# A change to a kernel

A Trainium2 kernel in Tile for eight cores. Each change is traced through the code before it is run; then its result is given, and at the end why.

## The inputs

From the reference program:

~~~python
kernel_name = 'mk_flamingo_gated_d1_seqx_r8_8a1ce5'
~~~

The reference program's inputs, by name, type and shape, before any split over the cores:

~~~text
x: bfloat16 [128, 64, 128]
ctx_1024: bfloat16 [128, 64, 128]
g_xattn: bfloat16 [1]
g_ffn: bfloat16 [1]
L0_xattn_Wq: bfloat16 [128, 128]
L0_xattn_Wk: bfloat16 [128, 128]
L0_xattn_Wv: bfloat16 [128, 128]
L0_xattn_Wp: bfloat16 [128, 128]
L0_xattn_bp: bfloat16 [128]
L0_ffn_gate_kernel: bfloat16 [128, 8]
L0_ffn_w0_kernel: bfloat16 [8, 128, 256]
L0_ffn_w1_kernel: bfloat16 [8, 128, 256]
L0_ffn_wo_kernel: bfloat16 [8, 256, 128]
~~~

## The kernel

This version passes the check below. Parts that the changes do not touch are left out, as marked.

~~~python
import numpy as np
import ml_dtypes
from concourse import mybir
F32 = mybir.dt.float32
BF16 = mybir.dt.bfloat16
AF = mybir.ActivationFunctionType
OP = mybir.AluOpType
AX = mybir.AxisListType
NE = 8
def input_shard_spec():
    eight = ("core_a", "core_b", "hbm")
    return {"x": (eight, None, None), "ctx_1024": (eight, None, None)}
def _consts():
    pos = np.arange(64, dtype=np.float64)
    theta = 1.0 / 10000.0 ** (2.0 * np.arange(64) / 128.0)
    ang = pos[:, None] * theta[None, :]
    c = np.repeat(np.cos(ang), 2, axis=1)
    s = np.repeat(np.sin(ang), 2, axis=1)
    s[:, 0::2] *= -1.0
    feat = np.stack([c.T, s.T], axis=1).reshape(128, 128)
    tok = np.tile(np.stack([c, s], axis=1).reshape(64, 256), (2, 1))
    mask = np.zeros((128, 4, 64))
    for p in range(128):
        mask[p, (p % 32) // 8, :] = 1.0
    mask = np.ascontiguousarray(mask.reshape(128, 256).astype(ml_dtypes.bfloat16)).view(np.float32)
    f32 = np.concatenate([mask, feat, tok], axis=1).astype(np.float32)
    sel = np.zeros((128, 8, 128))
    for n in range(8):
        sel[n, n, :] = 1.0
    eye = np.eye(128)
    cen = (eye - 1.0 / 128.0).astype(ml_dtypes.bfloat16)
    return eye.astype(ml_dtypes.bfloat16), cen, sel.reshape(128, 1024).astype(ml_dtypes.bfloat16), f32
BIAS = (18500, 14700, 3000, 900)
ABIAS = (5900, 1500, 5100, 5800)
PBIAS = (27000, -900, 2700, 24600)
VBIAS = (10400, 2500, 3600, 2800)
WARM = 1.6
FILL = 0.0
RATE = 1.0
OWED = 200
CREDIT = 600
FILL_TO = 8000
KP = (0, 1, 2)
VP = (0, 1, 2, 3)
PB = {(0, 3), (0, 4), (0, 6), (0, 7), (1, 1), (1, 2), (1, 3), (2, 1), (2, 4), (2, 5), (2, 6), (3, 3)}
ENGINES = ("PE", "ACT", "DVE", "POOL", "SP")
LIMIT = {"s": 3, "a": 2, "b": 2, "o": 1, "gl": 4, "prod": 4, "xs": 3, "h1s": 3}
SAB = ("s", "a", "b")
class _Plan:
    def __init__(self):
        self.ops, self.writer, self.readers, self.kind, self.release = [], {}, {}, {}, {}
        self.bias, self.now_bias, self.warm, self.cols = [], 0, WARM, []
    def val(self, name, *kinds):
        self.kind[name] = kinds
    def at(self, name, t):
        self.release[name] = t
    def op(self, engines, fn, r=(), w=(), lat=0, heavy=0, cols=None):
        self.bias.append(self.now_bias)
        k = len(self.ops)
        engines = dict(engines)
        self.cols.append(cols if cols is not None else 1.2 * engines.get("PE", 0))
        if self.warm and "PE" in engines:
            engines["PE"] = int(engines["PE"] / self.warm)
        self.ops.append((engines, fn, tuple(r), tuple(w), lat, heavy))
        for n in r:
            self.readers.setdefault(n, []).append(k)
        for n in w:
            self.writer.setdefault(n, []).append(k)
    @staticmethod
    def gap(a, b):
        if a == b:
            return 0 if a == "PE" else 60
        return 205 if a == "PE" else 155
    def run(self, noise=None):
        n = len(self.ops)
        preds = [set() for _ in range(n)]
# ... lines 77 to 102 left out
        live, frees = set(), []
        wait = [len(p) for p in preds]
        ready = []
        def arrive(k):
            t = max([self.release.get(x, 0) for x in self.ops[k][2]], default=0)
            ready.append((k, t))
# ... lines 109 to 165 left out
        return starts
    def emit(self, starts, filler, until):
        last, owed = 0, 0.0
        for t, k, e in starts:
            if e == "PE" and t < until:
                owed += RATE * (t - last)
                n = max(0, int((t - last) / 66 + FILL) if t > 6000 else int((t - last - 60) / 130))
                n = max(n, int((owed - OWED) / 128)) if t > 6000 else n
                filler(n)
                owed -= 128 * n
            self.ops[k][1](e)
            if e == "PE":
                c = self.ops[k][0][e]
                owed = max(owed + RATE * c - self.cols[k], -CREDIT)
                last = t + c
def kernel(tc, ins, outs):
    nc = tc.nc
    out = outs[0]
    eye_np, cen_np, sel_np, f32_np = _consts()
    c_eye = nc.inline_tensor(eye_np, name="c_eye")
    c_cen = nc.inline_tensor(cen_np, name="c_cen")
    c_sel = nc.inline_tensor(sel_np, name="c_sel")
    c_f32 = nc.inline_tensor(f32_np, name="c_f32")
    NF = f32_np.shape[1]
    xv = ins["x"][:, :, :].flatten_outer_dims().rearrange("(h g p i) e -> h p g (i e)", h=2, g=2, i=2)
    cv = ins["ctx_1024"][:, :, :].flatten_outer_dims().rearrange("(h g p i) e -> h p g (i e)", h=2, g=2, i=2)
    with (
        tc.sbuf_pool(name="const", bufs=1) as cp,
        tc.sbuf_pool(name="act", bufs=1) as ap_,
        tc.sbuf_pool(name="work", bufs=4) as wk,
        tc.psum_pool(name="ps_s", bufs=3) as pss,
        tc.psum_pool(name="ps_a", bufs=2) as psa,
        tc.psum_pool(name="ps_b", bufs=2) as psb,
        tc.psum_pool(name="ps_o", bufs=1) as pso,
    ):
        x_in = [cp.tile([128, 4, 128], BF16, name=f"x_in{h}") for h in range(2)]
        ctx_in = [cp.tile([128, 4, 128], BF16, name=f"ctx_in{h}") for h in range(2)]
        ident = cp.tile([128, 128], BF16, name="ident")
        cen = cp.tile([128, 128], BF16, name="cen")
        sel8 = cp.tile([128, 8, 128], BF16, name="sel8")
        cf = cp.tile([128, NF], F32, name="cf")
        wload = [cp.tile([128, 128], BF16, name=f"wload{i}") for i in range(4)]
        gsc = cp.tile([128, 2], BF16, name="gsc")
        bpl = cp.tile([1, 128], BF16, name="bpl")
        gate = cp.tile([128, 8], BF16, name="gate")
        w0 = cp.tile([128, 8, 256], BF16, name="w0")
        w1 = cp.tile([128, 8, 256], BF16, name="w1")
        wo = cp.tile([128, 8, 2, 128], BF16, name="wo")
        gi = lambda t: t[:].rearrange("p (g i) e -> p g (i e)", i=2)
        nc.sync.dma_start(out=gi(x_in[0]), in_=xv[0])
        nc.scalar.dma_start(out=gi(ctx_in[0]), in_=cv[0])
        nc.sync.dma_start(out=ident[:], in_=c_eye[:, :])
        nc.scalar.dma_start(out=wload[1][:], in_=ins["L0_xattn_Wk"][:, :])
        nc.sync.dma_start(out=wload[0][:], in_=ins["L0_xattn_Wq"][:, :])
        nc.scalar.dma_start(out=cf[:, 0:256], in_=c_f32[:, 0:256])
        nc.sync.dma_start(out=wload[2][:], in_=ins["L0_xattn_Wv"][:, :])
        nc.scalar.preload_act_table_set("exp_and_others")
        nc.sync.dma_start(out=cf[:, 256:512], in_=c_f32[:, 256:512])
        nc.sync.dma_start(out=gi(ctx_in[1]), in_=cv[1])
        nc.sync.dma_start(out=gi(x_in[1]), in_=xv[1])
        nc.sync.dma_start(out=gsc[:, 0:1], in_=ins["g_xattn"][:].unsqueeze(0).to_broadcast([128, 1]))
        nc.sync.dma_start(out=gsc[:, 1:2], in_=ins["g_ffn"][:].unsqueeze(0).to_broadcast([128, 1]))
        nc.sync.dma_start(out=wload[3][:], in_=ins["L0_xattn_Wp"][:, :])
        nc.sync.dma_start(out=gate[:], in_=ins["L0_ffn_gate_kernel"][:, :])
        nc.sync.dma_start(out=cen[:], in_=c_cen[:, :])
        nc.sync.dma_start(out=bpl[:], in_=ins["L0_xattn_bp"][:].unsqueeze(0))
        nc.sync.dma_start(out=sel8[:].rearrange("p n m -> p (n m)"), in_=c_sel[:, :])
        nc.sync.dma_start(out=w0[:], in_=ins["L0_ffn_w0_kernel"][:, :, :].rearrange("n e h -> e n h"))
        nc.sync.dma_start(out=w1[:], in_=ins["L0_ffn_w1_kernel"][:, :, :].rearrange("n e h -> e n h"))
        nc.sync.dma_start(
            out=wo[:].rearrange("p n c e -> p n (c e)"),
            in_=ins["L0_ffn_wo_kernel"][:, :, :].rearrange("n (p c) e -> p n (c e)", c=2))
# ... lines 238 to 240 left out
        ones1 = cp.tile([2, 128], BF16, name="ones1")
        mhalf = cp.tile([128, 4], F32, name="mhalf")
        vflat = [ap_.tile([128, 576], BF16, name=f"vblk{h}") for h in range(4)]
        vblk = [v[:].rearrange("p (a b c d) -> p a b c d", a=2, b=16, c=2) for v in vflat]
        th = cp.tile([128, 2], F32, name="th")
        thh = cp.tile([128, 1], F32, name="thh")
        Q4 = range(4)
        qt = lambda nm, shp, dt: [ap_.tile(shp, dt, name=f"{nm}{q}") for q in Q4]
        xT = qt("xT", [128, 256], BF16)
        xn = qt("xn", [128, 2, 128], BF16)
        xnT = qt("xnT", [128, 2, 128], BF16)
        qT = qt("qT", [128, 256], BF16)
        ctxT = qt("ctxT", [128, 256], BF16)
        kk = qt("kk", [128, 2, 256], BF16)
        vv = qt("vv", [128, 2, 2, 128], BF16)
        vvs = qt("vvs", [128, 2, 2, 128], BF16)
        kks = qt("kks", [128, 2, 256], BF16)
        qexp = qt("qexp", [128, 4, 4, 64], BF16)
        kT = qt("kT", [128, 256], BF16)
        pts = [[ap_.tile([128, 2, 2, 4, 64], BF16, name=f"pt{q}_{g}") for g in range(2)] for q in Q4]
        rec_all = ap_.tile([128, 4, 16, 2], F32, name="rec")
        rec = [rec_all[:, q] for q in Q4]
        okay = [ap_.tile([128, 128], BF16, name=f"okay{i}") for i in range(2)]
        pay = [ap_.tile([128, 256 + 2 * (q == 0)], BF16, name=f"pay{q}") for q in Q4]
        res = [t[:, 0:256].rearrange("p (i e) -> p i e", i=2) for t in pay]
        every = [ap_.tile([128, 8, 256 + 2 * (q == 0)], BF16, name=f"every{q}") for q in Q4]
        again = qt("again", [128, 8, 256], BF16)
        onec = cp.tile([128, 1], BF16, name="onec")
        cnt = ap_.tile([1, 1], F32, name="cnt")
        bad = ap_.tile([1, 1], mybir.dt.int32, name="bad")
        attn = qt("attn", [128, 2, 128], BF16)
        aT = qt("aT", [128, 256], BF16)
        x1 = qt("x1", [128, 2, 128], F32)
        x2 = qt("x2", [128, 2, 128], BF16)
        x2T = qt("x2T", [128, 256], BF16)
        wTr = qt("wTr", [128, 256], BF16)
        wB = qt("wB", [128, 8, 256], BF16)
        st1, st2 = qt("st1", [128, 2, 6], F32), qt("st2", [128, 2, 6], F32)
        mv1, mv2 = qt("mv1", [128, 2, 2], F32), qt("mv2", [128, 2, 2], F32)
        ve1, ve2 = qt("ve1", [128, 2], F32), qt("ve2", [128, 2], F32)
        rs1, rs2 = qt("rs1", [128, 2], F32), qt("rs2", [128, 2], F32)
        top, ss = qt("top", [128, 2, 8], F32), qt("ss", [128, 2, 1], F32)
        uu, sel, tt = qt("uu", [128, 2, 8], F32), qt("sel", [128, 2, 8], F32), qt("tt", [128, 2, 8], F32)
        ww = qt("ww", [128, 2, 128], BF16)
        wd = [nc.dram_tensor(f"wd{q}", [8, 256], BF16) for q in Q4]
        wall = [cp.tile([128, 128], BF16, name=f"wall{i}") for i in range(3)]
        wallv = cp.tile([128, 256], BF16, name="wallv")
        gcc = cp.tile([128, 2, 8], BF16, name="gcc")
        gc_f = cp.tile([128, 8], F32, name="gc_f")
        wpg_f = cp.tile([128, 8], F32, name="wpg_f")
        wpr = cp.tile([128, 136], BF16, name="wpr")
        wpg_lo = cp.tile([128, 8], BF16, name="wpg_lo")
        idg = cp.tile([128, 136], BF16, name="idg")
        bpr = cp.tile([2, 136], BF16, name="bpr")
        bps = cp.tile([1, 128], BF16, name="bps")
        bpc = cp.tile([128, 2], BF16, name="bpc")
        bg = cp.tile([2, 8], F32, name="bg")
        plan = _Plan()
        EN_ = {"DVE": nc.vector, "POOL": nc.gpsimd}
        op, val, at = plan.op, plan.val, plan.at
        T = {}
        pools = {"s": pss, "a": psa, "b": psb, "o": pso}
        def bank(name, shape, dt):
            if name not in T:
                (k,) = plan.kind[name]
                T[name] = pools[k].tile(shape, dt, name=k)
            return T[name]
        def work(name, shape, dt):
            if name not in T:
                T[name] = wk.tile(shape, dt, name=plan.kind[name][0])
            return T[name]
        def copy(e, out, in_):
            if e == "ACT":
                return nc.scalar.copy(out, in_)
            return nc.vector.tensor_copy(out=out, in_=in_)
        def vset(q):
            nc.vector.memset(vflat[q][:].bitcast(F32), 0.0)
            for b in range(2):
                nc.vector.memset(vblk[q][64 * b : 64 * b + 64, :, :, b, 8:9], 1.0)
        sw = lambda a: a.rearrange("p (m t) -> p m t", t=2)
        xt = lambda src, q: [src[q // 2][:, 2 * (q % 2) + i, :] for i in range(2)]
        def transp(name, srcs):
            p = bank(name, [128, 2, 128], BF16)
            for i, s in enumerate(srcs):
                nc.tensor.transpose(p[0 : s.free_size(), i, :], s, ident[:])
        def wtr(i):
            nc.tensor.transpose(bank(f"ptw{i}", [128, 2, 128], BF16)[:, 0, :], wload[i][:], ident[:])
        for nm, t in (("inx01", 11020), ("ident", 11700), ("ctx01", 11600), ("Wk", 12050), ("Wq", 12300), ("cfa", 12800),
                      ("Wv", 13000), ("cfb", 13600), ("ctx23", 14000), ("inx23", 14400), ("g", 14800), ("Wp", 15300),
                      ("gate", 15600), ("cen", 16100), ("bpl", 16300), ("sel8", 16700), ("w0", 18600), ("w1", 20200), ("wo", 21800)):
            at(nm, t - 8700)
        xs_ = {0: "inx01", 1: "inx01", 2: "inx23", 3: "inx23"}
        cs_ = {0: "ctx01", 1: "ctx01", 2: "ctx23", 3: "ctx23"}
        for q in Q4:
            op({"DVE": 350}, lambda e, q=q: vset(q), w=[f"vset{q}"])
        def ev(name, n):
            return {"ACT": int(51 + 0.833 * n), "DVE": int(66 + 0.52 * n)}
        val("ptw0", "s", "a", "b"), val("ptw1", "s", "a", "b"), val("ptw2", "s", "a", "b"), val("ptw3", "s", "a", "b")
        op({"PE": 107}, lambda e: wtr(1), r=["Wk", "ident"], w=["ptw1"])
        def f(e):
            p = T["ptw1"][:, 0, :]
            copy(e, wall[1][:], p)
            for t in range(2):
                copy(e, sw(wall[2][:])[:, :, t], sw(p)[:, :, 1 - t])
        op({"ACT": 370, "DVE": 393}, f, r=["ptw1"], w=["wallk"])
        op({"PE": 107}, lambda e: wtr(0), r=["Wq", "ident"], w=["ptw0"])
        op(ev("", 128), lambda e: copy(e, wall[0][:], T["ptw0"][:, 0, :]), r=["ptw0"], w=["wallq"])
        op({"PE": 107}, lambda e: wtr(2), r=["Wv", "ident"], w=["ptw2"])
        def f(e):
            p = T["ptw2"][:, 0, :]
            copy(e, wallv[:, 0:128], p)
            for t in range(2):
                copy(e, sw(wallv[:, 128:256])[:, :, t], sw(p)[:, :, 1 - t])
        op({"ACT": 370, "DVE": 393}, f, r=["ptw2"], w=["wallv"])
        def f(e):
            nc.scalar.activation(th[:], gsc[:], AF.Tanh)
            nc.scalar.mul(thh[:], th[:, 1:2], 0.5)
        op({"ACT": 300}, f, r=["g"], w=["th"])
        op({"PE": 107}, lambda e: wtr(3), r=["Wp", "ident"], w=["ptw3"])
        def f(e):
            if e == "ACT":
                nc.scalar.mul(wpr[:, 0:128], T["ptw3"][:, 0, :], th[:, 0:1])
            else:
                nc.vector.tensor_scalar(out=wpr[:, 0:128], in0=T["ptw3"][:, 0, :], scalar1=th[:, 0:1], scalar2=None, op0=OP.mult)
        op({"ACT": 251, "DVE": 200}, f, r=["ptw3", "th"], w=["wpr"])
        val("pg", "s"), val("pg2", "s"), val("pb1", "s"), val("pb2", "s")
        op({"PE": 30}, lambda e: nc.tensor.matmul(bank("pg", [128, 8], F32)[:], lhsT=cen[:], rhs=gate[:], start=True, stop=True),
           r=["cen", "gate"], w=["pg"])
        def f(e):
            nc.vector.tensor_copy(out=gc_f[:], in_=T["pg"][:])
            nc.vector.tensor_copy(out=gcc[:, 0, :], in_=gc_f[:])
            nc.vector.tensor_tensor(out=gcc[:, 1, :], in0=gc_f[:], in1=gcc[:, 0, :], op=OP.subtract)
        op({"DVE": 480}, f, r=["pg"], w=["gcc"])
        def f(e):
            p = bank("pg2", [128, 8], F32)
            for r in range(2):
                nc.tensor.matmul(p[:], lhsT=wload[3][:], rhs=gcc[:, r, :], start=(r == 0), stop=(r == 1))
        op({"PE": 60}, f, r=["gcc", "Wp"], w=["pg2"])
        def f(e):
            nc.vector.tensor_scalar(out=wpg_f[:], in0=T["pg2"][:], scalar1=th[:, 0:1], scalar2=None, op0=OP.mult)
            nc.vector.tensor_copy(out=wpr[:, 128:136], in_=wpg_f[:])
            nc.vector.tensor_tensor(out=wpg_lo[:], in0=wpg_f[:], in1=wpr[:, 128:136], op=OP.subtract)
        op({"DVE": 540}, f, r=["pg2", "th"], w=["wpg"])
        def f(e):
            nc.gpsimd.tensor_copy(out=idg[:, 0:128], in_=ident[:])
            nc.gpsimd.tensor_copy(out=idg[:, 128:136], in_=gcc[:, 0, :])
        op({"POOL": 400}, f, r=["gcc", "ident"], w=["idg"])
        op({"DVE": 163}, lambda e: nc.vector.tensor_scalar(out=bps[:], in0=bpl[:], scalar1=th[0:1, 0:1], scalar2=None, op0=OP.mult),
           r=["bpl", "th"], w=["bps"])
        op({"PE": 90}, lambda e: nc.tensor.transpose(bank("pb1", [128, 128], BF16)[:, 0:1], bps[:], ident[0:1, 0:1]),
           r=["bps", "ident"], w=["pb1"])
        def f(e):
            nc.vector.memset(bpc[:], 0.0)
            nc.vector.memset(bpr[:], 0.0)
            nc.vector.memset(ones1[:], 1.0)
            nc.vector.tensor_copy(out=bpr[0:1, 0:128], in_=bps[:])
            nc.vector.tensor_copy(out=bpc[:, 0:1], in_=T["pb1"][:, 0:1])
        op({"DVE": 480}, f, r=["pb1", "bps"], w=["bpc"])
        def f(e):
            p = bank("pb2", [2, 8], F32)
            for r in range(2):
                nc.tensor.matmul(p[:], lhsT=bpc[:], rhs=gcc[:, r, :], start=(r == 0), stop=(r == 1))
        op({"PE": 30}, f, r=["bpc", "gcc"], w=["pb2"])
        def f(e):
            nc.vector.tensor_copy(out=bg[:], in_=T["pb2"][:])
            nc.vector.tensor_copy(out=bpr[0:1, 128:136], in_=bg[0:1, :])
        op({"DVE": 210}, f, r=["pb2"], w=["bpr"])
        def front(q):
            def f(e):
                if q == 0:
                    nc.vector.memset(mhalf[:], -0.5)
                x = xt(x_in, q)
                for j in range(2):
                    nc.vector.bn_stats(out=st1[q][:, j, :], in_=x[j])
                for j in range(2):
                    nc.vector.bn_aggr(out=mv1[q][:, j, :], in_=st1[q][:, j, :])
                nc.vector.tensor_scalar(out=ve1[q][:], in0=mv1[q][:, :, 1], scalar1=1e-5, scalar2=None, op0=OP.add)
            op({"DVE": 720}, f, r=[xs_[q]], w=[f"mv1{q}"])
            op({"POOL": 664}, lambda e: nc.gpsimd.tensor_tensor(out=rs1[q][:], in0=ve1[q][:], in1=mhalf[:, 0:2], op=OP.pow),
               r=[f"mv1{q}"], w=[f"rs1{q}"])
            def f(e):
                x = xt(x_in, q)
                for j in range(2):
                    EN_[e].tensor_scalar(
                        out=xn[q][:, j, :], in0=x[j], scalar1=mv1[q][:, j, 0:1], scalar2=rs1[q][:, j : j + 1],
                        op0=OP.subtract, op1=OP.mult)
# ... lines 427 to 431 left out
            op({"PE": 213}, lambda e: nc.tensor.matmul(
                bank(f"pq{q}", [128, 256], F32)[:], lhsT=wall[0][:], rhs=xnT[q][:].rearrange("e i p -> e p i"), start=True, stop=True),
               r=[f"xnT{q}", "wallq"], w=[f"pq{q}"])
            op({"ACT": 264, "DVE": 335}, lambda e: copy(e, qT[q][:], T[f"pq{q}"][:]), r=[f"pq{q}"], w=[f"qT{q}"])
            op({"DVE": 600}, lambda e: nc.vector.tensor_tensor(
                out=qexp[q][:], in0=qT[q][:].rearrange("p (b q) -> p b q", q=64).unsqueeze(2).to_broadcast([128, 4, 4, 64]),
                in1=msk.unsqueeze(1).to_broadcast([128, 4, 4, 64]), op=OP.mult), r=[f"qT{q}", "cfa"], w=[f"qexp{q}"])
# ... lines 439 to 443 left out
            def f(e):
                p = bank(f"pk{q}", [128, 2, 256], F32)
                for r in range(2):
                    nc.tensor.matmul(p[:, r, :], lhsT=wall[1 + r][:], rhs=ctxT[q][:], start=True, stop=True)
            op({"PE": 426}, f, r=[f"ctxT{q}", "wallk"], w=[f"pk{q}"])
            kv = lambda a: a[:].rearrange("p s (b q) -> p s b q", q=64)
            if q in KP:
                op({"ACT": 478}, lambda e: nc.scalar.copy(kks[q][:], T[f"pk{q}"][:]), r=[f"pk{q}"], w=[f"kks{q}"])
                op({"POOL": 1107}, lambda e: nc.gpsimd.tensor_tensor(
                    out=kv(kk[q]), in0=kv(kks[q]), in1=ctab.unsqueeze(2).to_broadcast([128, 2, 4, 64]), op=OP.mult),
                   r=[f"kks{q}", "cfa"], w=[f"kk{q}"])
            else:
                op({"DVE": 602}, lambda e: nc.vector.tensor_tensor(
                    out=kv(kk[q]), in0=kv(T[f"pk{q}"]), in1=ctab.unsqueeze(2).to_broadcast([128, 2, 4, 64]), op=OP.mult),
                   r=[f"pk{q}", "cfa"], w=[f"kk{q}"])
            op({"DVE": 202, "POOL": 623}, lambda e: (nc.vector if e == "DVE" else nc.gpsimd).tensor_tensor(
                out=kT[q][:], in0=kk[q][:, 0, :], in1=kk[q][:, 1, :], op=OP.add), r=[f"kk{q}"], w=[f"kT{q}"])
            val(f"pv{q}", *SAB)
            plan.now_bias = VBIAS[q]
            def f(e):
                p = bank(f"pv{q}", [128, 2, 256], F32)
                for t in range(2):
                    nc.tensor.matmul(p[:, t, :], lhsT=ctxT[q][:, 128 * t : 128 * t + 128], rhs=wallv[:], start=True, stop=True)
            op({"PE": 426}, f, r=[f"ctxT{q}", "wallv"], w=[f"pv{q}"])
            va = lambda a: a[:].rearrange("p t s f -> p t (s f)")
            if q in VP:
                op({"ACT": 478}, lambda e: nc.scalar.copy(va(vvs[q]), T[f"pv{q}"][:]), r=[f"pv{q}"], w=[f"vvs{q}"])
                op({"POOL": 1107}, lambda e: nc.gpsimd.tensor_tensor(
                    out=va(vv[q]), in0=va(vvs[q]), in1=vtab.unsqueeze(1).to_broadcast([128, 2, 256]), op=OP.mult),
                   r=[f"vvs{q}", "cfb"], w=[f"vv{q}"])
            else:
                op({"DVE": 602}, lambda e: nc.vector.tensor_tensor(
                    out=va(vv[q]), in0=T[f"pv{q}"][:], in1=vtab.unsqueeze(1).to_broadcast([128, 2, 256]), op=OP.mult),
                   r=[f"pv{q}", "cfb"], w=[f"vv{q}"])
            for b in range(2):
                ps = slice(64 * b, 64 * b + 64)
                op({"DVE": 202, "POOL": 623}, lambda e, b=b, ps=ps: (nc.vector if e == "DVE" else nc.gpsimd).tensor_tensor(
                    out=vblk[q][ps, :, :, b, 0:8],
                    in0=vv[q][ps, :, 0, :].rearrange("p t (h d) -> p t h d", d=8),
                    in1=vv[q][ps, :, 1, :].rearrange("p t (h d) -> p t h d", d=8), op=OP.add),
                   r=[f"vv{q}", f"vset{q}"], w=[f"vblk{q}"])
            val(f"pxt{q}", "s")
            op({"PE": 214}, lambda e: transp(f"pxt{q}", xt(x_in, q)), r=[xs_[q], "ident", f"pt{q}0"], w=[f"pxt{q}"])
            op(ev("", 256), lambda e: copy(e, *nat(xT[q], T[f"pxt{q}"])), r=[f"pxt{q}"], w=[f"xT{q}"])
        def attention(q):
            for gp in range(2):
                val(f"sa{q}{gp}", "a"), val(f"sb{q}{gp}", "b")
                def f(e, gp=gp):
                    sc = [bank(f"s{'ab'[g]}{q}{gp}", [128, 2, 4, 64], F32) for g in range(2)]
                    for s in range(2):
                        for b in range(2):
                            for g in range(2):
                                gg, bt = 2 * gp + g, 2 * s + b
                                nc.tensor.matmul(
                                    sc[g][64 * b : 64 * b + 64, s, :, :],
                                    lhsT=kT[q][32 * gg : 32 * gg + 32, 64 * bt : 64 * bt + 64],
                                    rhs=qexp[q][32 * gg : 32 * gg + 32, bt, :, :],
                                    start=True, stop=True, skip_group_check=True)
                op({"PE": 430}, f, cols=512, r=[f"kT{q}", f"qexp{q}"], w=[f"sa{q}{gp}", f"sb{q}{gp}", "scm"])
                for g in range(2):
                    op({"ACT": 478}, lambda e, g=g, gp=gp: nc.scalar.activation(
                        pts[q][gp][:, g], T[f"s{'ab'[g]}{q}{gp}"][:], AF.Exp, scale=float(1.0 / np.sqrt(8.0))),
                       r=[f"s{'ab'[g]}{q}{gp}"], w=[f"pt{q}{gp}"])
            val(f"ov{q}", "s")
            for hh in range(2):
                def f(e, hh=hh):
                    ovt = bank(f"ov{q}", [128, 512], F32)
                    ov = ovt[:, 0:288].rearrange("p (h b d) -> p h b d", h=16, b=2)
                    for hd in range(8 * hh, 8 * hh + 8):
                        for s in range(2):
                            nc.tensor.matmul(
                                ov[64 * s : 64 * s + 64, hd, :, :],
                                lhsT=pts[q][hd // 8][:, (hd // 4) % 2, s, hd % 4, :],
                                rhs=vblk[q][:, s, hd, :, :], start=True, stop=True, skip_group_check=True)
                op({"PE": 850}, f, cols=288, r=[f"pt{q}{hh}", f"vblk{q}"] + ([f"ovx{q}"] if hh else []), w=[f"ov{q}"] + ([] if hh else [f"ovx{q}"]))
            def f(e):
                ov = T[f"ov{q}"][:, 0:288].rearrange("p (h b d) -> p h b d", h=16, b=2)
                nc.vector.reciprocal(out=rec[q], in_=ov[:, :, :, 8])
                nc.vector.tensor_tensor(
                    out=attn[q][:].rearrange("p b (h d) -> p h b d", d=8), in0=ov[:, :, :, 0:8],
                    in1=rec[q].unsqueeze(3).to_broadcast([128, 16, 2, 8]), op=OP.mult)
            op({"DVE": 730}, f, r=[f"ov{q}"], w=[f"attn{q}", f"rec{q}"])
        def guard():
            flat = rec_all[:].rearrange("p q h b -> p (q h b)")
            def f(e):
                nc.vector.tensor_scalar(out=okay[0][:], in0=flat, scalar1=1e-30, scalar2=None, op0=OP.is_ge)
                nc.vector.scalar_tensor_tensor(out=okay[1][:], in0=flat, scalar=1e30, in1=okay[0][:], op0=OP.is_le, op1=OP.mult,
                    accum_out=pay[0][:, 256:257])
            op({"DVE": 470}, f, r=[f"rec{q}" for q in Q4], w=["okay"])
        def true_max_attention(q):
            for gg in range(4):
                for s in range(2):
                    sc = psa.tile([128, 4, 64], F32, name="a")
                    for b in range(2):
                        for hd in range(4):
                            bt = 2 * s + b
                            nc.tensor.matmul(
                                sc[64 * b : 64 * b + 64, hd, :], lhsT=qexp[q][32 * gg : 32 * gg + 32, bt, hd, :],
                                rhs=kT[q][32 * gg : 32 * gg + 32, 64 * bt : 64 * bt + 64],
                                start=True, stop=True, skip_group_check=True)
                    top_ = wk.tile([128, 4], F32, name="rowmax")
                    low = wk.tile([128, 4, 64], F32, name="shifted")
                    pr = wk.tile([128, 4, 64], BF16, name="probs")
                    nc.vector.reduce_max(out=top_[:], in_=sc[:], axis=AX.X)
                    nc.vector.tensor_tensor(out=low[:], in0=sc[:], in1=top_[:].unsqueeze(2).to_broadcast([128, 4, 64]), op=OP.subtract)
                    nc.scalar.activation(pr[:], low[:], AF.Exp, scale=float(1.0 / np.sqrt(8.0)))
                    pb = psb.tile([128, 4, 64], BF16, name="b")
                    for b in range(2):
                        rows = slice(64 * b, 64 * b + 64)
                        for hd in range(4):
                            nc.tensor.transpose(pb[rows, hd, :], pr[rows, hd, :], ident[rows, rows])
                    nc.vector.tensor_copy(out=pts[q][gg // 2][:, gg % 2, s], in_=pb[:])
        def post(q):
            val(f"pat{q}", "s")
            op({"PE": 214}, lambda e: transp(f"pat{q}", [attn[q][:, b, :] for b in range(2)]), r=[f"attn{q}"], w=[f"pat{q}", f"patm{q}"])
            op(ev("", 256), lambda e: copy(
                e, aT[q][:].rearrange("f (s b q) -> f b s q", s=2, b=2),
                T[f"pat{q}"][:].rearrange("f b (s q) -> f b s q", s=2)), r=[f"pat{q}"], w=[f"aT{q}"])
            val(f"pp{q}", "s")
            def f(e):
                pp = bank(f"pp{q}", [128, 2, 136], F32)
                mm = nc.tensor.matmul
                for i in range(2):
                    o, ol, lx = pp[:, i, :], pp[:, i, 128:136], xT[q][:, i::2]
                    mm(o, lhsT=lx, rhs=idg[:], start=(i == 0), stop=False, skip_group_check=True)
                    mm(ol, lhsT=lx, rhs=gcc[:, 1, :], start=False, stop=False, skip_group_check=True)
                    mm(o, lhsT=ones1[:], rhs=bpr[:], start=False, stop=False, skip_group_check=True)
            op({"PE": 500}, f, cols=288, r=[f"xT{q}", "idg", "gcc", "bpr", "bpc", "wpr", "wpg", f"patm{q}"], w=[f"pp{q}", f"ppx{q}"])
            def f(e):
                pp = T[f"pp{q}"]
                mm = nc.tensor.matmul
                for i in range(2):
                    o, ol, la = pp[:, i, :], pp[:, i, 128:136], aT[q][:, i::2]
                    mm(o, lhsT=la, rhs=wpr[:], start=False, stop=False, skip_group_check=True)
                    mm(ol, lhsT=la, rhs=wpg_lo[:], start=False, stop=(i == 1), skip_group_check=True)
            op({"PE": 260}, f, r=[f"ppx{q}", f"aT{q}", "wpr", "wpg"], w=[f"pp{q}"])
            def f(e):
                xo = T[f"pp{q}"][:, :, 0:128]
                for i in range(2):
                    nc.vector.bn_stats(out=st2[q][:, i, :], in_=xo[:, i, :])
                for i in range(2):
                    nc.vector.bn_aggr(out=mv2[q][:, i, :], in_=st2[q][:, i, :])
                nc.vector.tensor_scalar(out=ve2[q][:], in0=mv2[q][:, :, 1], scalar1=1e-5, scalar2=None, op0=OP.add)
            op({"DVE": 740}, f, r=[f"pp{q}"], w=[f"mv2{q}"])
            op({"POOL": 664}, lambda e: nc.gpsimd.tensor_tensor(out=rs2[q][:], in0=ve2[q][:], in1=mhalf[:, 0:2], op=OP.pow),
               r=[f"mv2{q}"], w=[f"rs2{q}"])
            op({"ACT": 264, "DVE": 335}, lambda e: copy(e, x1[q][:], T[f"pp{q}"][:, :, 0:128]), r=[f"pp{q}"], w=[f"x1{q}"])
            def f(e):
                lg = T[f"pp{q}"][:, :, 128:136]
                bc = lambda a: a.to_broadcast([128, 2, 8])
                for i in range(2):
                    nc.vector.max(out=top[q][:, i, :], in_=lg[:, i, :])
                nc.vector.tensor_tensor(out=sel[q][:], in0=lg, in1=bc(top[q][:, :, 1:2]), op=OP.is_ge)
                nc.vector.tensor_tensor(out=ss[q][:], in0=top[q][:, :, 0:1], in1=top[q][:, :, 1:2], op=OP.add)
                nc.vector.scalar_tensor_tensor(out=uu[q][:], in0=bc(ss[q][:]), scalar=-0.5, in1=lg, op0=OP.mult, op1=OP.add)
            op({"DVE": 530}, f, r=[f"pp{q}"], w=[f"uu{q}"])
            def f(e):
                for i in range(2):
                    EN_[e].tensor_scalar(
                        out=x2[q][:, i, :], in0=x1[q][:, i, :], scalar1=mv2[q][:, i, 0:1], scalar2=rs2[q][:, i : i + 1],
                        op0=OP.subtract, op1=OP.mult)
            op({"DVE": 512, "POOL": 1540}, f, r=[f"x1{q}", f"rs2{q}"], w=[f"x2{q}"])
            def f(e):
                for i in range(2):
                    nc.scalar.activation(tt[q][:, i, :], uu[q][:, i, :], AF.Tanh, scale=rs2[q][:, i : i + 1])
            op({"ACT": 386}, f, r=[f"uu{q}", f"rs2{q}"], w=[f"tt{q}"])
            op({"DVE": 85}, lambda e: nc.vector.scalar_tensor_tensor(
                out=ww[q][:, :, 0:8], in0=tt[q][:], scalar=1.0, in1=sel[q][:], op0=OP.add, op1=OP.mult), r=[f"tt{q}"], w=[f"ww{q}"])
# ... lines 612 to 616 left out
            def f(e):
                np_ = 8 if q else 128
                src = T[f"pw{q}"][0:np_].rearrange("e i p -> e (i p)")
                if e == "ACT":
                    nc.scalar.mul(wTr[q][0:np_, :], src, thh[0:np_, :])
                else:
                    nc.vector.tensor_scalar(out=wTr[q][0:np_, :], in0=src, scalar1=thh[0:np_, :], scalar2=None, op0=OP.mult)
# ... lines 624 to 630 left out
        def moe(q):
            val(f"acc{q}", "o")
            for n in range(NE):
# ... lines 634 to 636 left out
                    def f(e, n=n, i=i):
                        xs = work(f"xs{i}", [128, 2, 256], BF16)
                        xb = x2T[q][:].unsqueeze(1).to_broadcast([128, 2, 256])
                        src = T[f"wb{i}"][:] if e == "DVE" else wB[q][:, n : n + 2, :]
                        (nc.vector if e == "DVE" else nc.gpsimd).tensor_tensor(out=xs[:], in0=src, in1=xb, op=OP.mult)
                    if q == 0:
                        val(f"wb{i}", "s")
                        def g(e, n=n, i=i):
                            pb = bank(f"wb{i}", [128, 2, 256], F32)
                            for r in range(2):
                                nc.tensor.matmul(pb[:, r, :], lhsT=sel8[:, n + r, :], rhs=wTr[q][:], start=True, stop=True)
# ... lines 648 to 657 left out
                def f(e, n=n, i=i):
                    a = bank(f"h0{i}", [128, 2, 256], F32)
                    for c in range(2):
                        nc.tensor.matmul(a[:, c, :], lhsT=w0[:, n, c::2], rhs=x2T[q][:], start=True, stop=True)
                op({"PE": 270}, f, r=[f"x2T{q}", "w0", "scm"], w=[f"h0{i}"])
                op({"ACT": 478}, lambda e, i=i: nc.scalar.activation(work(f"gl{i}", [128, 2, 256], BF16)[:], T[f"h0{i}"][:], AF.Silu),
                   r=[f"h0{i}", "silu"], w=[f"gl{i}"])
                def f(e, n=n, i=i, xsn=xsn):
                    b = bank(f"h1{i}", [128, 2, 256], F32)
                    for c in range(2):
                        nc.tensor.matmul(b[:, c, :], lhsT=w1[:, n, c::2], rhs=T[xsn][:, n % 2, :], start=True, stop=True)
                op({"PE": 270}, f, r=[xsn, "w1", "scm"], w=[f"h1{i}"])
                if (q, n) in PB:
                    val(f"h1s{i}", "h1s")
                    op({"ACT": 478}, lambda e, i=i: nc.scalar.copy(work(f"h1s{i}", [128, 2, 256], BF16)[:], T[f"h1{i}"][:]),
                       r=[f"h1{i}"], w=[f"h1s{i}"])
                    op({"POOL": 1107, "DVE": 331}, lambda e, i=i: EN_[e].tensor_tensor(
                        out=work(f"prod{i}", [128, 2, 256], BF16)[:], in0=T[f"h1s{i}"][:], in1=T[f"gl{i}"][:], op=OP.mult),
                       r=[f"h1s{i}", f"gl{i}"], w=[f"prod{i}"])
                else:
                    op({"DVE": 602}, lambda e, i=i: nc.vector.tensor_tensor(
                        out=work(f"prod{i}", [128, 2, 256], BF16)[:], in0=T[f"h1{i}"][:], in1=T[f"gl{i}"][:], op=OP.mult),
                       r=[f"h1{i}", f"gl{i}"], w=[f"prod{i}"])
                def f(e, n=n, i=i):
                    acc = bank(f"acc{q}", [128, 2, 128], F32)
                    prod = T[f"prod{i}"]
                    for c in range(2):
                        for k in range(2):
                            nc.tensor.matmul(
                                acc[:, k, :], lhsT=prod[:, c, 128 * k : 128 * k + 128], rhs=wo[:, n, c, :],
                                start=(n == 0 and c == 0 and k == 0), stop=(n == 7 and c == 1 and k == 1),
                                skip_group_check=True)
                op({"PE": 265}, f, r=[f"prod{i}", "wo"] + ([f"o{q}{n - 1}"] if n else [f"o{q - 1}7"] if q else []), heavy=650, w=[f"acc{q}", f"o{i}"])
            op({"DVE": 335}, lambda e: nc.vector.tensor_tensor(out=res[q], in0=T[f"acc{q}"][:], in1=x1[q][:], op=OP.add),
               r=[f"acc{q}", f"x1{q}"] + ["okay"] * (q == 0), w=[f"res{q}"], lat=2000)
        first, last, pv = [], [], []
        for q in Q4:
            plan.now_bias = BIAS[q]
            front(q)
            plan.now_bias = ABIAS[q]
            attention(q)
            pv.append(len(plan.ops))
        plan.now_bias = 0
        guard()
        op({"ACT": 1283}, lambda e: None, r=[f"pt{q}{g}" for q in Q4 for g in range(2)], w=["silu"])
        for q in Q4:
            plan.now_bias = PBIAS[q]
            first.append(len(plan.ops))
            post(q)
            plan.now_bias, plan.warm = 0, 0
            moe(q)
            last.append(len(plan.ops))
            plan.warm = WARM
        starts = plan.run()
        dum = cp.tile([128, 128], BF16, name="dum")
        idle = pso.tile([128, 128], F32, name="o")
        def filler(n):
            for _ in range(n):
                nc.tensor.matmul(idle[:], lhsT=dum[:], rhs=dum[:], start=True, stop=True, skip_group_check=True)
        EN = mybir.EngineType
        with tc.manual_schedule(engines={EN.PE, EN.Activation, EN.DVE, EN.Pool}):
            nc.vector.memset(dum[:], 1.0)
            nc.gpsimd.memset(onec[:], 1.0)
            nc.gpsimd.memset(pay[0][:, 256:258], 0.0)
            nc.vector.memset(ww[0][:].rearrange("p a b -> p (a b)").bitcast(F32), 0.0)
            plan.emit(starts, filler, next(t for t, k, e in starts if "silu" in plan.ops[k][3]) + FILL_TO)
        ov_ = out[:, :, :].flatten_outer_dims().rearrange("(r q p i) e -> q p r (i e)", r=8, q=4, i=2)
        def gather(dst, src, *also):
            with tc.collective(replica_groups=[list(range(8))], shared_outs=[t[:] for t in dst], sems=4) as cc:
                incs = [cc.remote_dma_broadcast_einops(dst[q][:], src[q], remote_sem=cc.sems[q], repeat="R p f -> S p R f") for q in range(4)]
                for q in range(4):
                    cc.wait_inc(cc.sems[q], incs[q], acquire=[dst[q][:]])
            for q in range(4):
                for k, eng in enumerate((nc.sync, nc.scalar)):
                    eng.dma_start(out=ov_[q][:, 4 * k : 4 * k + 4, :], in_=dst[q][:, 4 * k : 4 * k + 4, 0:256])
        gather(every, [t[:] for t in pay])
        total = pss.tile([1, 8], F32, name="s")
        nc.tensor.matmul(total[:], lhsT=onec[:], rhs=every[0][:, :, 256], start=True, stop=True)
        nc.vector.reduce_sum(out=cnt[:], in_=total[:], axis=AX.X)
        nc.vector.tensor_scalar(out=bad[:], in0=cnt[:], scalar1=131071.5, scalar2=None, op0=OP.is_gt)
        flag = nc.values_load(bad[0:1, 0:1], min_val=0, max_val=1)
        with tc.If(flag > 0):
            T.clear()
            for q in Q4:
                true_max_attention(q)
                for k in [*range(pv[q] - 3, pv[q]), *range(first[q], last[q])]:
                    plan.ops[k][1](next(iter(plan.ops[k][0])))
            gather(again, [t[:, 0:256] for t in pay])
~~~

## The check

Each version is built for the chip and then run in the instruction-level simulator with its race detector on. The run must end, and the outputs must be finite and agree with the reference within bounds. A version can fail by a data race, a semaphore race, a deadlock, NaN or inf, wrong values, a read of memory that it has not written, or a refusal by the build. The simulator fills memory that was never written with NaN and refuses most reads of bytes that still belong to an earlier tile. Tile gives a tile its slot at its first write; tiles of one tag take their slots in the order in which the code first writes them, while other ready work may be reordered; a deadlock over slots is found when the kernel is built.

## Change 1, to the kernel above

~~~diff
--- before.py
+++ after.py
@@ -29,7 +29,8 @@
         sel[n, n, :] = 1.0
     eye = np.eye(128)
     cen = (eye - 1.0 / 128.0).astype(ml_dtypes.bfloat16)
-    return eye.astype(ml_dtypes.bfloat16), cen, sel.reshape(128, 1024).astype(ml_dtypes.bfloat16), f32
+    head = np.kron(np.eye(16), np.ones((8, 8)))
+    return np.concatenate([eye, head], axis=1).astype(ml_dtypes.bfloat16), cen, sel.reshape(128, 1024).astype(ml_dtypes.bfloat16), f32
 BIAS = (18500, 14700, 3000, 900)
 ABIAS = (5900, 1500, 5100, 5800)
 PBIAS = (27000, -900, 2700, 24600)
@@ -200,7 +201,8 @@
     ):
         x_in = [cp.tile([128, 4, 128], BF16, name=f"x_in{h}") for h in range(2)]
         ctx_in = [cp.tile([128, 4, 128], BF16, name=f"ctx_in{h}") for h in range(2)]
-        ident = cp.tile([128, 128], BF16, name="ident")
+        ident_head = cp.tile([128, 256], BF16, name="ident_head")
+        ident, head = ident_head[:, 0:128], ident_head[:, 128:256]
         cen = cp.tile([128, 128], BF16, name="cen")
         sel8 = cp.tile([128, 8, 128], BF16, name="sel8")
         cf = cp.tile([128, NF], F32, name="cf")
@@ -214,7 +216,7 @@
         gi = lambda t: t[:].rearrange("p (g i) e -> p g (i e)", i=2)
         nc.sync.dma_start(out=gi(x_in[0]), in_=xv[0])
         nc.scalar.dma_start(out=gi(ctx_in[0]), in_=cv[0])
-        nc.sync.dma_start(out=ident[:], in_=c_eye[:, :])
+        nc.sync.dma_start(out=ident_head[:], in_=c_eye[:, :])
         nc.scalar.dma_start(out=wload[1][:], in_=ins["L0_xattn_Wk"][:, :])
         nc.sync.dma_start(out=wload[0][:], in_=ins["L0_xattn_Wq"][:, :])
         nc.scalar.dma_start(out=cf[:, 0:256], in_=c_f32[:, 0:256])
@@ -258,9 +260,17 @@
         qexp = qt("qexp", [128, 4, 4, 64], BF16)
         kT = qt("kT", [128, 256], BF16)
         pts = [[ap_.tile([128, 2, 2, 4, 64], BF16, name=f"pt{q}_{g}") for g in range(2)] for q in Q4]
-        rec_all = ap_.tile([128, 4, 16, 2], F32, name="rec")
-        rec = [rec_all[:, q] for q in Q4]
-        okay = [ap_.tile([128, 128], BF16, name=f"okay{i}") for i in range(2)]
+        rec = qt("rec", [128, 16, 2], F32)
+        ksq = qt("ksq", [128, 256], BF16)
+        escale = ap_.tile([128, 4], F32, name="escale")
+        bound = qt("bound", [128, 1], F32)
+        aq = cp.tile([128, 128], BF16, name="aq")
+        aq4 = cp.tile([128, 128], BF16, name="aq4")
+        aqs = cp.tile([128, 1], F32, name="aqs")
+        aqb = cp.tile([128, 1], BF16, name="aqb")
+        qnorm = cp.tile([128, 1], F32, name="qnorm")
+        quart = cp.tile([128, 1], F32, name="quart")
+        hq = cp.tile([128, 16], BF16, name="hq")
         pay = [ap_.tile([128, 256 + 2 * (q == 0)], BF16, name=f"pay{q}") for q in Q4]
         res = [t[:, 0:256].rearrange("p (i e) -> p i e", i=2) for t in pay]
         every = [ap_.tile([128, 8, 256 + 2 * (q == 0)], BF16, name=f"every{q}") for q in Q4]
@@ -322,9 +332,9 @@
         def transp(name, srcs):
             p = bank(name, [128, 2, 128], BF16)
             for i, s in enumerate(srcs):
-                nc.tensor.transpose(p[0 : s.free_size(), i, :], s, ident[:])
+                nc.tensor.transpose(p[0 : s.free_size(), i, :], s, ident)
         def wtr(i):
-            nc.tensor.transpose(bank(f"ptw{i}", [128, 2, 128], BF16)[:, 0, :], wload[i][:], ident[:])
+            nc.tensor.transpose(bank(f"ptw{i}", [128, 2, 128], BF16)[:, 0, :], wload[i][:], ident)
         for nm, t in (("inx01", 11020), ("ident", 11700), ("ctx01", 11600), ("Wk", 12050), ("Wq", 12300), ("cfa", 12800),
                       ("Wv", 13000), ("cfb", 13600), ("ctx23", 14000), ("inx23", 14400), ("g", 14800), ("Wp", 15300),
                       ("gate", 15600), ("cen", 16100), ("bpl", 16300), ("sel8", 16700), ("w0", 18600), ("w1", 20200), ("wo", 21800)):
@@ -382,7 +392,7 @@
             nc.vector.tensor_tensor(out=wpg_lo[:], in0=wpg_f[:], in1=wpr[:, 128:136], op=OP.subtract)
         op({"DVE": 540}, f, r=["pg2", "th"], w=["wpg"])
         def f(e):
-            nc.gpsimd.tensor_copy(out=idg[:, 0:128], in_=ident[:])
+            nc.gpsimd.tensor_copy(out=idg[:, 0:128], in_=ident)
             nc.gpsimd.tensor_copy(out=idg[:, 128:136], in_=gcc[:, 0, :])
         op({"POOL": 400}, f, r=["gcc", "ident"], w=["idg"])
         op({"DVE": 163}, lambda e: nc.vector.tensor_scalar(out=bps[:], in0=bpl[:], scalar1=th[0:1, 0:1], scalar2=None, op0=OP.mult),
@@ -485,6 +495,36 @@
             val(f"pxt{q}", "s")
             op({"PE": 214}, lambda e: transp(f"pxt{q}", xt(x_in, q)), r=[xs_[q], "ident", f"pt{q}0"], w=[f"pxt{q}"])
             op(ev("", 256), lambda e: copy(e, *nat(xT[q], T[f"pxt{q}"])), r=[f"pxt{q}"], w=[f"xT{q}"])
+        def query_bound():
+            val("pa1", *SAB), val("pa2", *SAB), val("pa3", *SAB)
+            op({"PE": 107}, lambda e: nc.tensor.matmul(
+                bank("pa1", [128, 128], F32)[:], lhsT=wall[0][:], rhs=wall[0][:], start=True, stop=True), r=["wallq"], w=["pa1"])
+            op({"DVE": 202}, lambda e: nc.vector.tensor_tensor(out=aq[:], in0=T["pa1"][:], in1=head, op=OP.mult), r=["pa1", "ident"], w=["aq"])
+            op({"PE": 107}, lambda e: nc.tensor.matmul(
+                bank("pa2", [128, 128], F32)[:], lhsT=aq[:], rhs=aq[:], start=True, stop=True), r=["aq"], w=["pa2"])
+            op({"ACT": 250}, lambda e: nc.scalar.activation(aq4[:], T["pa2"][:], AF.Square, accum_out=aqs[:]), r=["pa2"], w=["aqs"])
+            op({"DVE": 62}, lambda e: nc.vector.tensor_copy(out=aqb[:], in_=aqs[:]), r=["aqs"], w=["aqb"])
+            op({"PE": 60}, lambda e: nc.tensor.matmul(
+                bank("pa3", [128, 1], F32)[:], lhsT=head, rhs=aqb[:], start=True, stop=True), r=["aqb"], w=["pa3"])
+            op({"DVE": 70}, lambda e: nc.vector.tensor_copy(out=qnorm[:], in_=T["pa3"][:]), r=["pa3"], w=["qnorm"])
+            op({"POOL": 650}, lambda e: nc.gpsimd.tensor_tensor(out=qnorm[:], in0=qnorm[:], in1=quart[:], op=OP.pow), r=["qnorm"], w=["qnorm4"])
+            op({"DVE": 75}, lambda e: nc.vector.tensor_scalar(
+                out=hq[:], in0=head[:, 0::8], scalar1=qnorm[:], scalar2=128.0, op0=OP.mult, op1=OP.mult), r=["qnorm4"], w=["hq"])
+        def score_bound(q):
+            op({"DVE": 202, "ACT": 330, "POOL": 623}, lambda e: (
+                nc.scalar.activation(ksq[q][:], kT[q][:], AF.Square) if e == "ACT" else
+                EN_[e].tensor_tensor(out=ksq[q][:], in0=kT[q][:], in1=kT[q][:], op=OP.mult)), r=[f"kT{q}"], w=[f"ksq{q}"])
+            val(f"pz{q}", *SAB)
+            def f(e):
+                pz = bank(f"pz{q}", [128, 2, 16], F32)
+                for s in range(2):
+                    nc.tensor.matmul(pz[:, s, :], lhsT=ksq[q][:, 128 * s : 128 * s + 128], rhs=hq[:], start=True, stop=True, skip_group_check=True)
+            op({"PE": 200}, f, r=[f"ksq{q}", "hq"], w=[f"pz{q}"])
+            def f(e):
+                nc.vector.tensor_reduce(out=bound[q][:], in_=T[f"pz{q}"][:], op=OP.max, axis=AX.XY)
+                nc.vector.tensor_scalar(
+                    out=escale[:, q : q + 1], in0=bound[q][:], scalar1=400.0, scalar2=float(1.0 / np.sqrt(8.0)), op0=OP.is_le, op1=OP.mult)
+            op({"DVE": 225}, f, r=[f"pz{q}"], w=[f"esc{q}"])
         def attention(q):
             for gp in range(2):
                 val(f"sa{q}{gp}", "a"), val(f"sb{q}{gp}", "b")
@@ -501,9 +541,9 @@
                                     start=True, stop=True, skip_group_check=True)
                 op({"PE": 430}, f, cols=512, r=[f"kT{q}", f"qexp{q}"], w=[f"sa{q}{gp}", f"sb{q}{gp}", "scm"])
                 for g in range(2):
-                    op({"ACT": 478}, lambda e, g=g, gp=gp: nc.scalar.activation(
-                        pts[q][gp][:, g], T[f"s{'ab'[g]}{q}{gp}"][:], AF.Exp, scale=float(1.0 / np.sqrt(8.0))),
-                       r=[f"s{'ab'[g]}{q}{gp}"], w=[f"pt{q}{gp}"])
+                    op({"ACT": 520}, lambda e, g=g, gp=gp: nc.scalar.activation(
+                        pts[q][gp][:, g], T[f"s{'ab'[g]}{q}{gp}"][:], AF.Exp, scale=escale[:, q : q + 1]),
+                       r=[f"s{'ab'[g]}{q}{gp}", f"esc{q}"], w=[f"pt{q}{gp}"])
             val(f"ov{q}", "s")
             for hh in range(2):
                 def f(e, hh=hh):
@@ -518,18 +558,14 @@
                 op({"PE": 850}, f, cols=288, r=[f"pt{q}{hh}", f"vblk{q}"] + ([f"ovx{q}"] if hh else []), w=[f"ov{q}"] + ([] if hh else [f"ovx{q}"]))
             def f(e):
                 ov = T[f"ov{q}"][:, 0:288].rearrange("p (h b d) -> p h b d", h=16, b=2)
-                nc.vector.reciprocal(out=rec[q], in_=ov[:, :, :, 8])
+                nc.vector.reciprocal(out=rec[q][:], in_=ov[:, :, :, 8])
                 nc.vector.tensor_tensor(
                     out=attn[q][:].rearrange("p b (h d) -> p h b d", d=8), in0=ov[:, :, :, 0:8],
-                    in1=rec[q].unsqueeze(3).to_broadcast([128, 16, 2, 8]), op=OP.mult)
-            op({"DVE": 730}, f, r=[f"ov{q}"], w=[f"attn{q}", f"rec{q}"])
+                    in1=rec[q][:].unsqueeze(3).to_broadcast([128, 16, 2, 8]), op=OP.mult)
+            op({"DVE": 730}, f, r=[f"ov{q}"], w=[f"attn{q}"])
         def guard():
-            flat = rec_all[:].rearrange("p q h b -> p (q h b)")
-            def f(e):
-                nc.vector.tensor_scalar(out=okay[0][:], in0=flat, scalar1=1e-30, scalar2=None, op0=OP.is_ge)
-                nc.vector.scalar_tensor_tensor(out=okay[1][:], in0=flat, scalar=1e30, in1=okay[0][:], op0=OP.is_le, op1=OP.mult,
-                    accum_out=pay[0][:, 256:257])
-            op({"DVE": 470}, f, r=[f"rec{q}" for q in Q4], w=["okay"])
+            op({"DVE": 70}, lambda e: nc.vector.tensor_reduce(out=pay[0][:, 256:257], in_=escale[:], op=OP.min, axis=AX.X),
+               r=[f"esc{q}" for q in Q4], w=["okay"])
         def true_max_attention(q):
             for gg in range(4):
                 for s in range(2):
@@ -694,6 +730,9 @@
         for q in Q4:
             plan.now_bias = BIAS[q]
             front(q)
+            if q == 0:
+                query_bound()
+            score_bound(q)
             plan.now_bias = ABIAS[q]
             attention(q)
             pv.append(len(plan.ops))
@@ -718,9 +757,10 @@
         with tc.manual_schedule(engines={EN.PE, EN.Activation, EN.DVE, EN.Pool}):
             nc.vector.memset(dum[:], 1.0)
             nc.gpsimd.memset(onec[:], 1.0)
+            nc.gpsimd.memset(quart[:], 0.25)
             nc.gpsimd.memset(pay[0][:, 256:258], 0.0)
             nc.vector.memset(ww[0][:].rearrange("p a b -> p (a b)").bitcast(F32), 0.0)
-            plan.emit(starts, filler, next(t for t, k, e in starts if "silu" in plan.ops[k][3]) + FILL_TO)
+            plan.emit(starts, filler, min(next(t for t, k, e in starts if "silu" in plan.ops[k][3]) + FILL_TO, next(t for t, k, e in starts if "o00" in plan.ops[k][3])))
         ov_ = out[:, :, :].flatten_outer_dims().rearrange("(r q p i) e -> q p r (i e)", r=8, q=4, i=2)
         def gather(dst, src, *also):
             with tc.collective(replica_groups=[list(range(8))], shared_outs=[t[:] for t in dst], sems=4) as cc:
@@ -734,7 +774,7 @@
         total = pss.tile([1, 8], F32, name="s")
         nc.tensor.matmul(total[:], lhsT=onec[:], rhs=every[0][:, :, 256], start=True, stop=True)
         nc.vector.reduce_sum(out=cnt[:], in_=total[:], axis=AX.X)
-        nc.vector.tensor_scalar(out=bad[:], in0=cnt[:], scalar1=131071.5, scalar2=None, op0=OP.is_gt)
+        nc.vector.tensor_scalar(out=bad[:], in0=cnt[:], scalar1=1023.5 * float(np.float32(1.0 / np.sqrt(8.0)).astype(ml_dtypes.bfloat16)), scalar2=None, op0=OP.is_lt)
         flag = nc.values_load(bad[0:1, 0:1], min_val=0, max_val=1)
         with tc.If(flag > 0):
             T.clear()
~~~

### Trace

1. The hunks in the diff's order.
 - `_consts`: the first constant grows to [128, 256], with a block-diagonal `head` beside the identity.
 - Tiles: `ident_head` [128, 256] replaces `ident`; `ident` and `head` become column slices of it. The DMA target changes to match.
 - `rec_all` and `okay` go. New: four `rec` tiles, `ksq`, `escale`, `bound`, `aq`, `aq4`, `aqs`, `aqb`, `qnorm`, `quart`, `hq`.
 - `transp`, `wtr` and `idg` use `ident` without `[:]`.
 - New `query_bound` (PSUM `pa1` to `pa3`) and `score_bound(q)` (PSUM `pz{q}`), with tags out of `SAB`.
 - Exp takes `scale=escale[:, q : q + 1]` and waits for `esc{q}`.
 - `guard` becomes a min over `escale` into `pay[0][:, 256:257]`.
 - Calls after `front(q)`; memset of `quart`; a new `until`; a new threshold with `is_lt`.

2. Constant and slices. `np.kron(np.eye(16), np.ones((8, 8)))` is 128x128, so the concatenation is [128, 256] and matches `ident_head[:]`. Its values 0 and 1 are exact in bf16. Remaining uses are `ident[0:1, 0:1]` and `ident[rows, rows]`, with rows 0:64 or 64:128, which still select the identity block, since its columns come first. Any use in the omitted post lines cannot be seen. The plan value "ident" covers both halves, because one DMA brings them.

3. New SBUF bytes per partition: 256 for `ident_head`, 4 x 512 for `ksq`, 256 each for `aq` and `aq4`, and small columns. 512 are returned by `okay`. The growth is about 2 to 3 KiB. The largest families (`every`, `again`, `wB`, `pts`) are about 16 KiB each, far from 208 KiB in sum.

4. Writers before readers in `query_bound`. `wall[0]` is written under "wallq". `pa1` comes from a start=True matmul over all 128x128 outputs. `aq` takes one PSUM input and one SBUF input on DVE, which is legal: the Trainium skill's PSUM page allows at most one tensor input from PSUM. `pa2` reads `aq`. ACT writes `aq4` and `aqs`, and Square is listed among the activation functions. `aqb` is a copy of `aqs`; `pa3` is [128, 1], contraction 128. `qnorm` is written by DVE and then in place by POOL from SBUF operands only. `quart` is memset on gpsimd before `plan.emit`. `hq` reads `head[:, 0::8]`, 16 columns, into [128, 16]. Every element is written before use, and Tile derives the waits from the tile accesses, including the same-engine ones.

5. Does the mathematics hold? `pq` is `wall[0].T @ xn`, so the columns of `wall[0]` are query features, and `pa1` is their Gram matrix. Masking by 8x8 blocks leaves A_h, as `(p % 32) // 8` also groups heads by eight. `pa2` is A_h squared. The row sums of squares, summed by `head`, give the squared Frobenius norm of A_h squared. Power 0.25 gives a value at least the largest eigenvalue. The normalised row has squared norm at most 128, hence `scalar2=128.0`. Column h of `hq` is nonzero on rows 8h to 8h+7, so `pz` is a bound on |q|^2|k|^2 per key and head. At 400 the product is at most 20 and the exponent about 7: no overflow.

6. Partition alignment of `escale`. In `attention`, output partition 64b + r in half s is key token 64(2s+b) + r = 128s + 64b + r. In `score_bound`, `ksq[q][:, 128 * s : 128 * s + 128]` puts token 128s + p on partition p. With p = 64b + r they agree. The reduce takes the max over both s and 16 heads, so [128, 2, 16] gives [128, 1]. If only some partitions fail, the scale differs across keys of one softmax. Is that output used? The flag must then fire, step 8.

7. ACT with `scale=escale[:, q : q + 1]`: a [128, 1] fp32 SBUF pointer operand, which the Trainium skill's ScalarE page allows. Its producer is on DVE, and the plan lists `esc{q}` as a read. `escale` is one tile with four columns; each is written before its own exps. Scale 0 yields exp(0) = 1, finite.

8. The flag. A good partition carries fp32 0.35355339, rounded to bf16: 0.35355339 x 512 = 181.02, so 181/512 = 0.353515625. The sum over 128 partitions and 8 ranks is 1024 x 181/512 = 362, exact in fp32. The threshold is 1023.5 x 0.353515625 = 361.82. All good: 362 is not below. One bad: 361.65 is below, so bad = 1. NaN does not arise in the flag column, since `escale` is the result of `is_le` times a finite constant. The payload column is also rewritten before sending: `res0` lists "okay", and Tile orders the `pay[0]` writes before the broadcast reads.

9. Does the bound fire on drawn inputs? The weight scale is not shown. If it fires, `true_max_attention` overwrites `pts`, and the ops `range(pv[q] - 3, pv[q])` rerun. `pv[q]` is taken after `attention(q)`, whose last three ops are still the two PE `ov` ops and the DVE one, so the new ops before attention shift nothing. `range(first[q], last[q])` starts at `post`. The fallback needs `kT`, `qexp`, `vblk`, all intact. Either way the values are right.

10. The min into bf16. `tensor_reduce(out=pay[0][:, 256:257], ... op=OP.min)` reads fp32 and writes a 2-byte SBUF element. Would a low-precision accumulation check refuse it? Min selects and adds nothing, while the removed line wrote an actual sum by `accum_out` into the same bf16 column. The Trainium skill does not say what the builder does here; some risk stays open.

11. PSUM slots. `pa1` to `pa3` and `pz{q}` have one tile each, read by one op. Can a cycle form? `sa`/`sb` hold both a and b slots until `esc{q}`, which needs `pz{q}`, which may use s. s holders such as `ptw`, `pq` and `pxt` free without `esc` of a later q, except `ov{q}`, held until `pt{q}1`. A cycle would need three `ov` tiles plus all a and b slots stuck behind a later `pz`. Score matmuls for q have `kT{q}` ready no later than `ksq{q}`, so `sa`/`sb` may be taken before `pz{q}`, although `score_bound` precedes `attention` in the op order. How run picks and excludes such states lies partly in the omitted lines. The printed part shows no such state.

12. `until`. `idle` and `acc0` share the single slot of tag "o". A filler after `acc0`'s first write would touch a released tile. The new `min` includes the start time of the op that writes "o00", and the test `t < until` is strict, so no filler precedes that op at its own time nor follows it. The writer is labelled `f"o{i}"`, read elsewhere as `o{q}{n - 1}`, so "o00" is n = 0, q = 0. `next` finds it, with exactly one engine entry on PE.

13. Removed waits. `guard` no longer reads the `rec` tiles, so `res0` no longer waits for all of `rec`. Nothing else reads them beyond the attention op itself, on DVE. The old `guard` compared the `rec` values with 1e-30 and 1e30, which looks at overflow in the denominators; the bound replaces it. `score_bound` on ACT, DVE or POOL reads `kT` twice from SBUF starting at partition 0, so the quadrant rule for two SBUF inputs is met. `pz`'s two start=True matmuls write disjoint columns and each is complete, so clearing the bank's bits loses nothing.

14. Weighing. No fault closes on the printed lines. The open points are the min into bf16 at build and the omitted planner code. The riskiest access is the filler sharing the slot with `acc0`, closed by the `min(...)` in `plan.emit`. The forecast is that the version passes.

Verdict before the run: it passes the check (chance of passing: 80 in 100).

### Result

The version passed the check.

## Why change 1 passed

A near version deadlocked:

~~~text
concourse.bass_interp.DeadlockException: Deadlock detected!
Tile o_1108 (needed by I-1109, InstMatmult from kernel.py::722) is waiting for a slot of tag 'o' (without tag= or offset=, a tile's tag is its name) of pool 'ps_o' (bufs=1); all of that tag's slots are held by o_348.
If the tiles on a line above must be live at the same time, raise bufs= for their tag or give some of them another tag.
Core 0, ins I-1110, InstMatmult from kernel.py::722 deadlocked waiting for instruction I-1109, InstMatmult from kernel.py::722 to start in instruction I-1110
[cut]
~~~

From that version to this one:

~~~diff
--- before.py
+++ after.py
@@ -761,5 +761,5 @@
             nc.gpsimd.memset(pay[0][:, 256:258], 0.0)
             nc.vector.memset(ww[0][:].rearrange("p a b -> p (a b)").bitcast(F32), 0.0)
-            plan.emit(starts, filler, next(t for t, k, e in starts if "silu" in plan.ops[k][3]) + FILL_TO)
+            plan.emit(starts, filler, min(next(t for t, k, e in starts if "silu" in plan.ops[k][3]) + FILL_TO, next(t for t, k, e in starts if "o00" in plan.ops[k][3])))
         ov_ = out[:, :, :].flatten_outer_dims().rearrange("(r q p i) e -> q p r (i e)", r=8, q=4, i=2)
         def gather(dst, src, *also):
~~~

The riskiest place is the tag "o", which has one slot (`ps_o`, bufs=1). `idle` takes it at the first filler matmul, and `acc0` needs it at its first write, in the op labelled "o00". The slot frees only after the last access to `idle`. PE is under `tc.manual_schedule`, so a filler emitted behind the "o00" op cannot be moved in front of it. That filler keeps `idle` alive while it waits behind the matmul that needs the slot.

The near version bounded fillers only by the "silu" start plus `FILL_TO`. Its message says `o_1108`, needed by matmul I-1109, waits for the slot held by `o_348`. These are `acc0` and `idle`: counted back from the diff's hunk at line 730, line 722 is the `acc` matmul, and limiting the fillers is the only repair. So in that schedule the bound lay beyond the "o00" start, and a filler was issued there.

The new `min(...)` also takes the start of the first op that writes "o00". `emit` tests `t < until` before issuing fillers, so that op and later PE ops get none. The previous kernel had the old bound; there either the silu bound came no later than "o00" or no filler was counted between the two; its schedule is not printed.

The slot rule comes from the stated behaviour of Tile and the message. Tile found the cycle, so nothing would reach a chip. The other deciding points, the flag arithmetic (362 against 361.82) and the key-to-partition match of `escale`, hold on the printed lines.

The trace in hindsight. The forecast was right. Step 12 decided it, but it gave the danger wrongly: "would touch a released tile". With a later filler, `idle` is not released at all, and `acc0` waits for ever; the message shows a deadlock.

Step 13 is false in "on ACT, DVE or POOL reads `kT` twice": the ACT form, `nc.scalar.activation(ksq[q][:], kT[q][:], AF.Square)`, reads it once.

Recounted, step 8's 362, 361.82 and 361.65 stand. The pass settles step 10's doubt (the bf16 min builds) and step 11's (no PSUM slot cycle in this schedule). Step 11 rested on the left-out lines of `run`. Step 9's fallback path on large inputs: not run as far as the result shows.

To carry over. When a change shifts a computed schedule, check that the last filler matmul on a scratch tile comes before the first write of the next tile of its one-slot tag on the manually ordered engine.
